# A change to a kernel

A Trainium2 kernel in Tile. Each change is traced through the code before it is run; then its result is given, and at the end why.

## The inputs

From the reference program:

~~~python
kernel_name = 'mk_conv_seq_d2_conv_nhwc96_6575f0'
~~~

The reference program's inputs, by name, type and shape:

~~~text
x: float32 [4, 128, 96, 96]
L0_conv_g_w: float32 [64, 128]
L0_conv_g_b: float32 [64]
L0_conv_theta_w: float32 [64, 128]
L0_conv_theta_b: float32 [64]
L0_conv_phi_w: float32 [64, 128]
L0_conv_phi_b: float32 [64]
L0_conv_W_w: float32 [128, 64]
L0_conv_W_b: float32 [128]
L0_conv_bn_gamma: float32 [128]
L0_conv_bn_beta: float32 [128]
L0_conv_bn_mean: float32 [128]
L0_conv_bn_var: float32 [128]
L1_conv_g_w: float32 [64, 128]
L1_conv_g_b: float32 [64]
L1_conv_theta_w: float32 [64, 128]
L1_conv_theta_b: float32 [64]
L1_conv_phi_w: float32 [64, 128]
L1_conv_phi_b: float32 [64]
L1_conv_W_w: float32 [128, 64]
L1_conv_W_b: float32 [128]
L1_conv_bn_gamma: float32 [128]
L1_conv_bn_beta: float32 [128]
L1_conv_bn_mean: float32 [128]
L1_conv_bn_var: float32 [128]
~~~

## The kernel

This version passes the check below.

~~~python
from contextlib import ExitStack
import concourse.bass as bass
import concourse.tile as tile
from concourse import mybir
from concourse.bass import ts
from concourse.masks import make_identity
from concourse._compat import with_exitstack
F32 = mybir.dt.float32
I32 = mybir.dt.int32
AF = mybir.ActivationFunctionType
ALU = mybir.AluOpType
AX = mybir.AxisListType
PSUM = bass.MemoryType.PSUM
P = 128
B, C, CI, H, W = 4, 128, 64, 96, 96
HW = H * W
NK = (H // 2) * (W // 2)
QT = 512
NQ = HW // QT
KT = 128
NKT = NK // KT
GT = 6
CC = 4 * W
MC = 384
NMC = NK // MC
BN_EPS = 1e-5
PARAMS = ["g_w", "g_b", "theta_w", "theta_b", "phi_w", "phi_b", "W_w", "W_b",
          "bn_gamma", "bn_beta", "bn_mean", "bn_var"]
PT = 2 * QT
NP = HW // PT
KB = 2
NB = NKT // KB
J_VISIT, J_NORMALISE, J_PROJECT = 0, (3, 5), (5, 7)
CHUNKS = 6
EXPS = 7
FIRST_GT = 3
WARM = (5, 3)
ORDER = ((0, 0), (1, 0), (0, 1), (2, 0), (1, 1), (3, 0), (2, 1), (3, 1))
SHIFT = 35.0
SUM_MIN, SUM_MAX = 1e-20, 1e30
@with_exitstack
def shifted_blocks(ctx: ExitStack, tc: tile.TileContext, x: bass.AP, layers, out: bass.AP, flag):
    nc = tc.nc
    const = ctx.enter_context(tc.tile_pool(name="const", bufs=1))
    prep = ctx.enter_context(tc.tile_pool(name="prep", bufs=1))
    xp = ctx.enter_context(tc.tile_pool(name="xp", bufs=3))
    kvp = ctx.enter_context(tc.tile_pool(name="kvp", bufs=2))
    work = ctx.enter_context(tc.tile_pool(name="work", bufs=2))
    ps_sc = ctx.enter_context(tc.tile_pool(name="ps_sc", bufs=2, space=PSUM))
    ps_av = ctx.enter_context(tc.tile_pool(name="ps_av", bufs=1, space=PSUM))
    ps_misc = ctx.enter_context(tc.tile_pool(name="ps_misc", bufs=2, space=PSUM))
    engines = {mybir.EngineType.PE, mybir.EngineType.DVE, mybir.EngineType.Activation,
               mybir.EngineType.SP}
    ctx.enter_context(tc.manual_schedule(engines=engines))
    ident = const.tile([P, P], F32, name="ident")
    make_identity(nc, ident)
    eps = const.tile([P, 1], F32, name="eps")
    nc.vector.memset(eps, BN_EPS)
    nshift = const.tile([P, 1], F32, name="nshift")
    nc.vector.memset(nshift, -SHIFT)
    ones = const.tile([P, CI], F32, name="ones")
    nc.vector.memset(ones, 1.0)
    dens = const.tile([P, len(ORDER) * NP], F32, name="dens")
    recs = const.tile([P, len(ORDER) * NP], F32, name="recs")
    for t in (dens, recs):
        nc.vector.memset(t, 0.0)
    def load_x(b, n=6):
        xt = xp.tile([C, HW], F32, tag="x", name=f"x_{b}")
        src = x[b].rearrange("c h w -> c (h w)")
        for i in range(n):
            nc.sync.dma_start(out=xt[:, ts(i, HW // n)], in_=src[:, ts(i, HW // n)])
        return xt
    def as_row(src):
        return src.rearrange("(o c) -> o c", o=1)
    def transposed(src, rows, cols, name, twice=False):
        ps = ps_misc.tile([P, QT], F32, tag="misc", name=f"{name}_ps")
        nc.tensor.transpose(ps[:cols, :rows], src, ident[:rows, :rows])
        t = const.tile([2 * cols if twice else cols, rows], F32, name=name)
        nc.vector.tensor_copy(t[:cols, :], ps[:cols, :rows])
        if twice:
            nc.vector.tensor_copy(t[cols:, :], ps[:cols, :rows])
        return t
    class Layer:
        def __init__(self, l, p):
            self.l, self.p, self.col = l, p, {}
        def load_gphi(self, engines):
            self.gphi_nat = prep.tile([2 * CI, C], F32, name=f"gphi_nat_{self.l}")
            for i, key in enumerate(("g", "phi")):
                engines[i].dma_start(out=self.gphi_nat[ts(i, CI), :], in_=self.p[f"{key}_w"])
        def load_theta(self, engine):
            self.theta_nat = prep.tile([CI, C], F32, name=f"theta_nat_{self.l}")
            engine.dma_start(out=self.theta_nat, in_=self.p["theta_w"])
        def load_W(self, engine):
            self.W_nat = prep.tile([C, CI], F32, name=f"W_nat_{self.l}")
            engine.dma_start(out=self.W_nat, in_=self.p["W_w"])
        def make_std(self):
            self.std = prep.tile([C, 1], F32, name=f"std_{self.l}")
            nc.scalar.activation(self.std, self.col["bn_var"], AF.Sqrt, bias=eps)
        def make_gphi(self):
            self.gphi = transposed(self.gphi_nat, 2 * CI, C, f"gphiT_{self.l}")
        def make_theta(self):
            self.theta = transposed(self.theta_nat, CI, C, f"thetaT_{self.l}")
        def make_scale(self):
            self.inv = prep.tile([C, 1], F32, name=f"inv_{self.l}")
            nc.vector.reciprocal(self.inv, self.std)
            nc.vector.tensor_mul(self.inv, self.inv, self.col["bn_gamma"])
            self.W_bn = prep.tile([C, CI], F32, name=f"W_bn_{self.l}")
            nc.vector.tensor_scalar(self.W_bn, self.W_nat, self.inv, None, ALU.mult)
        def make_W(self):
            self.W = transposed(self.W_bn, C, CI, f"WT_{self.l}", twice=True)
        def make_shift(self):
            ps = ps_misc.tile([P, QT], F32, tag="misc", name=f"shift_ps_{self.l}")
            nc.tensor.matmul(
                ps[:, :1], lhsT=self.W[:CI, :], rhs=self.col["g_b"][:CI, :],
                start=True, stop=True,
            )
            shift = const.tile([C, 1], F32, name=f"shift_{self.l}")
            nc.vector.tensor_sub(shift, self.col["W_b"], self.col["bn_mean"])
            nc.vector.scalar_tensor_tensor(
                shift, shift, self.inv, self.col["bn_beta"], op0=ALU.mult, op1=ALU.add
            )
            nc.vector.tensor_add(shift, shift, ps[:, :1])
            self.shift = shift
    def columns(wanted, name, engine):
        rows = prep.tile([len(wanted), C], F32, name=f"rows_{name}")
        for i, (w, key) in enumerate(wanted):
            n = w.p[key].shape[0]
            for h in range(C // n):
                engine.dma_start(out=rows[i : i + 1, ts(h, n)], in_=as_row(w.p[key]))
        def make():
            cols = transposed(rows, len(wanted), C, f"cols_{name}")
            for i, (w, key) in enumerate(wanted):
                w.col[key] = cols[:, i : i + 1]
        return make
    class Block:
        def __init__(self, xt, w, store, name):
            self.xt, self.w, self.store, self.name = xt, w, store, name
        def begin_keys(self, gt):
            name, self.gt = self.name, gt
            self.gphi = kvp.tile([P, NK], F32, tag="gphi", name=f"gphi_{name}", bufs=1)
            self.phi = kvp.tile([P, NK], F32, tag="phi", name=f"phi_{name}")
            self.gT = kvp.tile([P, NKT, CI], F32, tag="gT", name=f"gT_{name}")
            self.centre = kvp.tile([P, 1], F32, tag="centre", name=f"centre_{name}")
        def products(self, r, ps):
            for h in range(2):
                nc.tensor.matmul(
                    ps[ts(h, CI), :CC], lhsT=self.w.gphi[:, ts(h, CI)],
                    rhs=self.xt[:, ts(r, CC)], start=True, stop=True,
                )
        def pool(self, r, ps):
            nc.vector.tensor_reduce(
                self.gphi[:, ts(r, CC // 4)].rearrange("p (h w) -> p h w", w=W // 2),
                ps[:, :CC].rearrange("p (h a w b) -> p h w a b", a=2, b=2, w=W // 2),
                AX.XY,
                ALU.max,
            )
        def pooled(self, r):
            ps = ps_misc.tile([P, QT], F32, tag="misc", name=f"gphi_ps_{self.name}_{r}")
            self.products(r, ps)
            self.pool(r, ps)
        def pooled_2(self, r):
            ps = ps_sc.tile([P, PT], F32, tag="sc", name=f"gphi_ps_{self.name}_{r}")
            for step in (self.products, self.pool):
                for c in range(2):
                    step(r + c, ps[:, ts(c, QT)])
        def spread_phi(self, i):
            gphi, phi, centre, n = self.gphi, self.phi, self.centre, self.gt * KT
            keys = ts(i, n)
            if i == 0:
                nc.vector.tensor_reduce(centre[CI:, :], gphi[CI:, keys], AX.X, ALU.add)
                nc.vector.tensor_scalar(centre[CI:, :], centre[CI:, :], -1.0 / n, None, ALU.mult)
            nc.scalar.activation(
                phi[CI:, keys], gphi[CI:, keys], AF.Identity, bias=centre[CI:, :]
            )
            nc.scalar.copy(phi[:CI, keys], phi[CI:, keys])
        def spread_g(self, i):
            gt = self.gt
            ps = ps_misc.tile([P, QT], F32, tag="misc", name=f"gT_ps_{self.name}_{i}")
            for j in range(gt):
                nc.tensor.transpose(
                    ps[:, ts(j, CI)], self.gphi[:CI, ts(i * gt + j, KT)], ident[:CI, :CI]
                )
            nc.vector.tensor_copy(
                self.gT[:, ts(i, gt), :],
                ps[:, : gt * CI].rearrange("p (t c) -> p t c", c=CI),
            )
        def spread(self, i):
            self.spread_phi(i)
            self.spread_g(i)
        def chunk_steps(self, i):
            return [lambda r=r: self.pooled(r) for r in range(i * CHUNKS, (i + 1) * CHUNKS)]
    class Pair:
        def __init__(self, blk, p, number):
            self.blk, self.p, self.number = blk, p, number
            self.name = f"{blk.name}_{p}"
            self.es = {}
            self.last = number == len(ORDER) * NP - 1
        def theta(self, ps):
            for h in range(2):
                nc.tensor.matmul(
                    ps[ts(h, CI), :], lhsT=self.blk.w.theta,
                    rhs=self.blk.xt[:, ts(2 * self.p + h, QT)], start=True, stop=True,
                )
        def take_theta(self, ps):
            self.th = work.tile([P, QT], F32, tag="theta", name=f"theta_{self.name}", bufs=3)
            nc.scalar.activation(self.th, ps, AF.Identity, bias=self.blk.w.col["theta_b"])
        def scores(self, k):
            ps = ps_sc.tile([P, PT], F32, tag="sc", name=f"sc_{self.name}_{k}")
            for c in range(2):
                for h in range(2):
                    nc.tensor.matmul(
                        ps[ts(c, CI), ts(h, QT)],
                        lhsT=self.blk.phi[ts(h, CI), ts(2 * k + c, CI)],
                        rhs=self.th[ts(h, CI), :], start=True, stop=True,
                    )
            e = work.tile([P, PT], F32, tag="exp", name=f"exp_{self.name}_{k}", bufs=EXPS)
            nc.scalar.activation(e, ps, AF.Exp, bias=nshift)
            self.es[k] = e
            if k == 1:
                self.sum = work.tile([P, PT], F32, tag="sum", name=f"sum_{self.name}", bufs=3)
                nc.vector.tensor_add(self.sum, self.es[0], e)
            elif k > 1 and not (self.last and k == NKT - 1):
                nc.vector.tensor_add(self.sum, self.sum, e)
        def values(self, k):
            if k == 0:
                self.av = ps_av.tile([P, PT], F32, tag="av", name=f"av_{self.name}")
            e = self.es[k]
            for h in range(2):
                for r in range(2):
                    nc.tensor.matmul(
                        self.av[ts(h, CI), ts(r, QT)], lhsT=self.blk.gT[ts(r, CI), k, :],
                        rhs=e[ts(r, CI), ts(h, QT)],
                        start=(k == 0), stop=(k == NKT - 1),
                    )
            if k == NKT - 1 and not self.last:
                self.halves = work.tile([P, PT], F32, tag="halves", name=f"halves_{self.name}")
                nc.scalar.copy(self.halves, self.av)
        def denominators(self, ps):
            parts = [self.sum, self.es[NKT - 1]] if self.last else [self.sum]
            for i, part in enumerate(parts):
                for h in range(2):
                    nc.tensor.matmul(
                        ps[ts(h, CI), :], lhsT=ones, rhs=part[:, ts(h, QT)],
                        start=(i == 0), stop=(i == len(parts) - 1),
                    )
        def inverses(self, src):
            for i in range(QT // P):
                nc.vector.reciprocal(self.rc[:, ts(i, P)], src[:, ts(i, P)])
        def take_denominators(self, ps):
            n = self.number
            self.rc = self.sum[:, :QT]
            nc.scalar.activation(self.rc, ps, AF.Identity, accum_out=dens[:, n : n + 1])
        def note(self, to):
            n = self.number
            nc.scalar.activation(to, self.rc, AF.Identity, accum_out=recs[:, n : n + 1])
        def add_halves(self):
            self.y = self.halves[:, :QT]
            nc.vector.tensor_add(self.y, self.y, self.halves[:, QT:])
        def normalise(self):
            nc.vector.tensor_mul(self.y, self.y, self.rc)
        def project(self):
            pss = []
            for h in range(2):
                pss.append(ps_misc.tile([P, QT], F32, tag="misc", name=f"W_ps_{self.name}_{h}"))
            for c in range(2):
                for h in range(2):
                    nc.tensor.matmul(
                        pss[h][ts(c, CI), :], lhsT=self.blk.w.W[ts(h, CI), ts(c, CI)],
                        rhs=self.y[ts(h, CI), :], start=True, stop=True,
                    )
            for h in range(2):
                dst = self.blk.xt[:, ts(2 * self.p + h, QT)]
                nc.vector.scalar_tensor_tensor(
                    dst, pss[h], self.blk.w.shift, dst, op0=ALU.add, op1=ALU.add
                )
            if self.blk.store is not None:
                cols = ts(self.p, PT)
                nc.sync.dma_start(out=self.blk.store[:, cols], in_=self.blk.xt[:, cols])
        def finish(self, den, check, result):
            n = QT // 2
            halves = work.tile([P, PT], F32, tag="halves", name=f"halves_{self.name}")
            y, half = halves[:, :QT], halves[:, QT:]
            nc.scalar.copy(half, self.av[:, QT:])
            nc.vector.tensor_add(y, self.av[:, :QT], half)
            for i in range(2):
                nc.vector.tensor_mul(y[:, ts(i, n)], y[:, ts(i, n)], self.rc[:, ts(i, n)])
            nc.scalar.activation(
                self.th, den, AF.Identity, accum_out=dens[:, self.number : self.number + 1]
            )
            self.note(self.th)
            pss = [
                ps_sc.tile([P, PT], F32, tag="sc", name=f"W_ps_{self.name}_{i}") for i in range(2)
            ]
            for i in range(2):
                for c in range(2):
                    for h in range(2):
                        nc.tensor.matmul(
                            pss[i][ts(c, CI), h * QT : h * QT + n],
                            lhsT=self.blk.w.W[ts(h, CI), ts(c, CI)],
                            rhs=y[ts(h, CI), ts(i, n)], start=True, stop=True,
                        )
            check()
            for i in range(2):
                for h in range(2):
                    first = (2 * self.p + h) * QT + i * n
                    dst = self.blk.xt[:, first : first + n]
                    nc.vector.scalar_tensor_tensor(
                        dst, pss[i][:, h * QT : h * QT + n], self.blk.w.shift, dst,
                        op0=ALU.add, op1=ALU.add,
                    )
                    nc.sync.dma_start(out=self.blk.store[:, first : first + n], in_=dst)
                if i == 0:
                    result()
    class Two:
        def __init__(self, one, two):
            self.both = (one, two)
        def denominators(self, ps):
            for i, pair in enumerate(self.both):
                for h in range(2):
                    nc.tensor.matmul(
                        ps[ts(2 * i + h, 32), :], lhsT=ones[:, :32],
                        rhs=pair.sum[:, ts(h, QT)], start=True, stop=True,
                    )
        def take_denominators(self, ps):
            self.both[0].take_denominators(ps)
            self.rc = self.both[0].rc
        def invert(self):
            self.both[0].inverses(self.rc)
            for i, pair in enumerate(self.both):
                pair.add_halves()
                pair.rc = pair.halves[:, QT:]
                for h in range(2):
                    for n in range(2):
                        nc.sync.dma_start(
                            out=pair.rc[ts(2 * h + n, 32), :], in_=self.rc[ts(2 * i + h, 32), :]
                        )
        def note(self):
            n = self.both[0].number
            nc.scalar.activation(self.rc, self.rc, AF.Identity, accum_out=recs[:, n : n + 1])
    ws = [Layer(l, p) for l, p in enumerate(layers)]
    ws[0].load_gphi((nc.scalar, nc.sync))
    xs = {0: load_x(0, 12)}
    ws[0].load_theta(nc.scalar)
    first_cols = columns(
        [(ws[0], "theta_b"), (ws[0], "bn_var"), (ws[1], "bn_var")], "first", nc.scalar
    )
    nc.scalar.preload_act_table(AF.Sqrt)
    rest = ("bn_gamma", "bn_beta", "bn_mean", "W_b", "g_b")
    other_cols = columns(
        [(w, key) for w in ws for key in rest] + [(ws[1], "theta_b")], "other", nc.sync
    )
    ws[0].load_W(nc.sync)
    ws[1].load_gphi((nc.sync, nc.sync))
    ws[1].load_theta(nc.sync)
    ws[1].load_W(nc.sync)
    blocks = []
    for b, l in ORDER:
        store = out[b].rearrange("c h w -> c (h w)") if l else None
        blocks.append(Block(None, ws[l], store, f"{b}_{l}"))
    def begin(n, gt=GT):
        blocks[n].xt = xs[ORDER[n][0]]
        blocks[n].begin_keys(gt)
    pairs = [Pair(blk, p, n * NP + p) for n, blk in enumerate(blocks) for p in range(NP)]
    total = len(pairs) * NB
    def visit(q, steps):
        two = Two(pairs[q - 2], pairs[q - 1]) if q > 1 else None
        later = pairs[q + 1 : q + 3]
        steps = list(steps)
        chunks = len(steps) > 1
        if chunks:
            for step in steps[:2]:
                step()
            ps = ps_sc.tile([P, PT], F32, tag="sc", name=f"den_theta_ps_{q}")
            den, room = ps[:, :QT], ps[:, QT:]
        else:
            den = ps_misc.tile([P, QT], F32, tag="misc", name=f"den_ps_{q}")
            room = ps_sc.tile([P, PT], F32, tag="sc", name=f"theta_ps_{q}_0")[:, :QT]
        if two:
            two.denominators(den)
        later[0].theta(room)
        if two:
            two.take_denominators(den)
        later[0].take_theta(room)
        if chunks:
            steps[2]()
        if len(later) > 1:
            room = ps_sc.tile([P, PT], F32, tag="sc", name=f"theta_ps_{q}_1")[:, :QT]
            later[1].theta(room)
            later[1].take_theta(room)
        for step in steps[3 if chunks else 0 :]:
            step()
        if two:
            two.invert()
        return two
    warm = ps_av.tile([P, PT], F32, tag="av", name="warm_ps")
    def busy(n):
        for i in range(n):
            nc.tensor.matmul(warm[:, :P], lhsT=ident, rhs=ident, start=True, stop=True)
    begin(0, FIRST_GT)
    b0 = blocks[0]
    busy(WARM[0])
    ws[0].make_gphi()
    busy(WARM[1])
    ws[0].make_theta()
    b0.pooled(0)
    b0.pooled(1)
    first_cols()
    for w in ws:
        w.make_std()
    nc.scalar.preload_act_table(AF.Exp)
    b0.pooled_2(2)
    th = ps_sc.tile([P, PT], F32, tag="sc", name="theta_ps_0")[:, :QT]
    pairs[0].theta(th)
    pairs[0].take_theta(th)
    b0.spread_phi(0)
    b0.pooled(4)
    b0.pooled(5)
    b0.pooled_2(6)
    b0.spread_phi(1)
    b0.spread_g(0)
    xs[1] = load_x(1)
    between = {0: 8, 1: 12, 3: 16, 4: 20}
    after = {
        0: [lambda: b0.spread_g(1)],
        1: [lambda: b0.spread_phi(2), lambda: b0.spread_g(2)],
        2: [lambda: b0.spread_phi(3), lambda: b0.spread_g(3)],
        4: [lambda: b0.spread_phi(4), lambda: b0.spread_g(4)],
        5: [lambda: b0.spread_phi(5), lambda: b0.spread_g(5)],
        6: [other_cols, ws[0].make_scale, ws[1].make_scale],
        7: [ws[0].make_W, ws[0].make_shift],
        NB: [ws[1].make_gphi, ws[1].make_theta],
        2 * NB: [ws[1].make_W, ws[1].make_shift],
    }
    keys, begins = {}, {}
    for n in range(1, len(blocks)):
        first = (n - 1) * NP
        first += first % 2 if n > 1 else 2
        for i in range(HW // CC // CHUNKS):
            keys.setdefault(first + 2 * i, [])[:0] = blocks[n].chunk_steps(i)
        begins[first] = n
        for i in range(NKT // GT):
            q = first + 2 * (((i + 1) * GT * KT * 4 // CC - 1) // CHUNKS + 1)
            step = lambda n=n, i=i: blocks[n].spread(i)
            if q < n * NP:
                keys.setdefault(q, []).append(step)
            else:
                after[(n * NP - 1) * NB + J_PROJECT[0]] = [step]
    loads = {4: 2, 31: 3}
    two = None
    for t in range(total + 1):
        if t < total:
            q, j = divmod(t, NB)
            if j == 0 and q in loads:
                xs[loads[q]] = load_x(loads[q])
            for k in range(j * KB, (j + 1) * KB):
                pairs[q].scores(k)
        if t in between:
            b0.pooled(between[t])
            b0.pooled(between[t] + 1)
            b0.pooled_2(between[t] + 2)
        if t:
            q, j = divmod(t - 1, NB)
            if two and q % 2 == 0 and j in J_PROJECT:
                two.both[J_PROJECT.index(j)].project()
            if q == len(pairs) - 1 and j == J_PROJECT[1]:
                pairs[-2].project()
            if t <= total:
                for k in range(j * KB, (j + 1) * KB):
                    pairs[q].values(k)
            if q == len(pairs) - 1 and j == J_VISIT:
                den = ps_misc.tile([P, QT], F32, tag="misc", name="den_ps")
                pairs[-2].denominators(den)
                pairs[-2].take_denominators(den)
                pairs[-2].inverses(pairs[-2].rc)
                pairs[-2].add_halves()
            if two and q % 2 == 0 and j in J_NORMALISE:
                if j == J_NORMALISE[0]:
                    two.note()
                two.both[J_NORMALISE.index(j)].normalise()
            if q == len(pairs) - 1 and j == J_NORMALISE[0]:
                pairs[-2].note(pairs[-2].rc)
                pairs[-2].normalise()
            if t == total - 1:
                den = ps_misc.tile([P, QT], F32, tag="misc", name="den_last_ps")
                pairs[-1].denominators(den)
                pairs[-1].rc = pairs[-1].sum[:, :QT]
                pairs[-1].inverses(den)
            if q % 2 == 0 and j == J_VISIT:
                if q in begins:
                    begin(begins[q])
                two = visit(q, keys.pop(q, []))
        for step in after.pop(t, []):
            step()
    assert not keys and not after
    good = const.tile([P, 2], F32, name="good")
    count = const.tile([1, 2], F32, name="count")
    good_ps = ps_misc.tile([P, QT], F32, tag="misc", name="good_ps")
    def check():
        for i, (sums, limit) in enumerate(((dens, SUM_MAX), (recs, 1.0 / SUM_MIN))):
            nc.vector.tensor_reduce(good[:, i : i + 1], sums, AX.X, ALU.add)
            nc.vector.tensor_scalar(good[:, i : i + 1], good[:, i : i + 1], limit, None, ALU.is_le)
        nc.tensor.matmul(good_ps[:1, :2], lhsT=ones[:, :1], rhs=good, start=True, stop=True)
    def result():
        nc.vector.tensor_reduce(count[:, 0:1], good_ps[:1, :2], AX.X, ALU.add)
        nc.vector.tensor_scalar(count[:, 1:2], count[:, 0:1], 2.0 * P, None, ALU.is_lt)
        nc.vector.tensor_copy(flag, count[:, 1:2])
    pairs[-1].finish(den, check, result)
@with_exitstack
def general_blocks(ctx: ExitStack, tc: tile.TileContext, x: bass.AP, layers, out: bass.AP):
    nc = tc.nc
    const = ctx.enter_context(tc.tile_pool(name="const", bufs=1))
    prep = ctx.enter_context(tc.tile_pool(name="prep", bufs=2))
    xp = ctx.enter_context(tc.tile_pool(name="xp", bufs=2))
    yp = ctx.enter_context(tc.tile_pool(name="yp", bufs=1))
    kvp = ctx.enter_context(tc.tile_pool(name="kvp", bufs=2))
    work = ctx.enter_context(tc.tile_pool(name="work", bufs=3))
    ps_max = ctx.enter_context(tc.tile_pool(name="ps_max", bufs=3, space=PSUM))
    ps_sc = ctx.enter_context(tc.tile_pool(name="ps_sc", bufs=2, space=PSUM))
    ps_av = ctx.enter_context(tc.tile_pool(name="ps_av", bufs=2, space=PSUM))
    ps_misc = ctx.enter_context(tc.tile_pool(name="ps_misc", bufs=1, space=PSUM))
    ident = const.tile([P, P], F32, name="ident")
    make_identity(nc, ident)
    eps = const.tile([P, 1], F32, name="eps")
    nc.vector.memset(eps, BN_EPS)
    def load_x(b):
        xt = xp.tile([C, HW], F32, tag="x", name=f"x_{b}")
        src = x[b].rearrange("c h w -> c (h w)")
        n = 6
        for i in range(n):
            nc.sync.dma_start(out=xt[:, ts(i, HW // n)], in_=src[:, ts(i, HW // n)])
        return xt
    def as_column(src):
        return src.rearrange("(c o) -> c o", o=1)
    def column(src, name):
        t = const.tile([src.shape[0], 1], F32, name=name)
        nc.scalar.dma_start(out=t, in_=as_column(src))
        return t
    def transposed(src, rows, cols, name):
        ps = ps_misc.tile([P, QT], F32, tag="misc", name=f"{name}_ps")
        nc.tensor.transpose(ps[:cols, :rows], src, ident[:rows, :rows])
        t = const.tile([cols, rows], F32, name=name)
        nc.vector.tensor_copy(t, ps[:cols, :rows])
        return t
    def load_layer(l, p):
        w = {}
        for name, pair in (("theta", ("theta", "theta")), ("gphi", ("g", "phi"))):
            nat = prep.tile([2 * CI, C], F32, tag="wnat", name=f"{name}_nat_{l}")
            bias = const.tile([2 * CI, 1], F32, name=f"{name}_b_{l}")
            for i, key in enumerate(pair):
                nc.scalar.dma_start(out=nat[ts(i, CI), :], in_=p[f"{key}_w"])
                nc.scalar.dma_start(out=bias[ts(i, CI), :], in_=as_column(p[f"{key}_b"]))
            w[name] = transposed(nat, 2 * CI, C, f"{name}T_{l}")
            w[f"{name}_b"] = bias
        W_b = column(p["W_b"], f"W_b_{l}")
        gamma = column(p["bn_gamma"], f"gamma_{l}")
        beta = column(p["bn_beta"], f"beta_{l}")
        mean = column(p["bn_mean"], f"mean_{l}")
        var = column(p["bn_var"], f"var_{l}")
        std = const.tile([C, 1], F32, name=f"std_{l}")
        nc.scalar.activation(std, var, AF.Sqrt, bias=eps)
        inv = const.tile([C, 1], F32, name=f"inv_{l}")
        nc.vector.reciprocal(inv, std)
        nc.vector.tensor_mul(inv, inv, gamma)
        shift = const.tile([C, 1], F32, name=f"shift_{l}")
        nc.vector.tensor_sub(shift, W_b, mean)
        nc.vector.scalar_tensor_tensor(shift, shift, inv, beta, op0=ALU.mult, op1=ALU.add)
        w["shift"] = shift
        W_nat = prep.tile([C, CI], F32, tag="Wnat", name=f"W_nat_{l}")
        nc.scalar.dma_start(out=W_nat, in_=p["W_w"])
        W_bn = prep.tile([C, CI], F32, tag="Wbn", name=f"W_bn_{l}")
        nc.vector.tensor_scalar(W_bn, W_nat, inv, None, ALU.mult)
        w["W"] = transposed(W_bn, C, CI, f"WT_{l}")
        return w
    def keys_and_values(xt, w, name):
        gphi = kvp.tile([P, NK], F32, tag="gphi", name=f"gphi_{name}")
        phi1 = kvp.tile([CI + 1, NK], F32, tag="phi1", name=f"phi1_{name}")
        gT = kvp.tile([P, NKT, 2 * CI], F32, tag="gT", name=f"gT_{name}")
        nc.gpsimd.memset(phi1[CI:, :], 1.0)
        nc.gpsimd.memset(gT[:, :, CI:], 1.0)
        def pooled(r):
            ps = ps_sc.tile([P, QT], F32, tag="sc", name=f"gphi_ps_{name}_{r}")
            nc.tensor.matmul(
                ps[:, :CC], lhsT=w["gphi"], rhs=xt[:, ts(r, CC)], start=True, stop=True
            )
            full = work.tile([P, CC], F32, tag="full", name=f"full_{name}_{r}")
            nc.scalar.activation(full, ps[:, :CC], AF.Identity, bias=w["gphi_b"])
            half = work.tile([P, CC // 2], F32, tag="half", name=f"half_{name}_{r}")
            fv = full.rearrange("p (n d) -> p n d", d=2)
            nc.vector.tensor_max(half, fv[:, :, 0], fv[:, :, 1])
            hv = half.rearrange("p (h d w) -> p h d w", d=2, w=W // 2)
            nc.vector.tensor_max(
                gphi[:, ts(r, CC // 4)].rearrange("p (h w) -> p h w", w=W // 2),
                hv[:, :, 0],
                hv[:, :, 1],
            )
        def spread(i):
            keys = ts(i, GT * KT)
            nc.scalar.copy(phi1[:CI, keys], gphi[CI:, keys])
            ps = ps_max.tile([P, QT], F32, tag="mx", name=f"gT_ps_{name}_{i}")
            for j in range(GT):
                nc.tensor.transpose(
                    ps[:, ts(j, CI)], gphi[:CI, ts(i * GT + j, KT)], ident[:CI, :CI]
                )
            nc.vector.tensor_copy(
                gT[:, ts(i, GT), :CI],
                ps[:, : GT * CI].rearrange("p (t c) -> p t c", c=CI),
            )
        per = GT * KT * 4 // CC
        for r in range(HW // CC):
            pooled(r)
            if r % per == 0 and r:
                spread(r // per - 1)
        spread(NKT // GT - 1)
        return gphi, phi1, gT
    def stage1(xt, w, phis, name):
        th = work.tile([P, QT], F32, tag="theta", name=f"theta_{name}")
        mx = work.tile([P, QT // P, NMC], F32, tag="mxs", name=f"mx_{name}")
        nm = work.tile([P, QT // P], F32, tag="nm", name=f"nm_{name}")
        def theta():
            ps = ps_misc.tile([P, QT], F32, tag="misc", name=f"theta_ps_{name}")
            nc.tensor.matmul(ps, lhsT=w["theta"], rhs=xt, start=True, stop=True)
            nc.scalar.activation(th, ps, AF.Identity, bias=w["theta_b"])
        def pair(a, c):
            pss = []
            for h in range(2):
                ps = ps_max.tile([P, QT], F32, tag="mx", name=f"max_ps_{name}_{a}_{c + h}")
                nc.tensor.matmul(
                    ps[:, :MC],
                    lhsT=th[ts(h, CI), ts(a, P)],
                    rhs=phis[h][ts(h, CI), ts(c + h, MC)],
                    start=True,
                    stop=True,
                )
                pss.append(ps)
            for h in range(2):
                nc.vector.tensor_reduce(
                    mx[:, a, c + h : c + h + 1], pss[h][:, :MC], AX.X, ALU.max
                )
        def negmax():
            nc.vector.tensor_reduce(nm, mx, AX.X, ALU.max, negate=True)
        def row():
            ps = ps_misc.tile([P, QT], F32, tag="misc", name=f"m_ps_{name}")
            for a in range(QT // P):
                nc.tensor.transpose(ps[:1, ts(a, P)], nm[:, a : a + 1], ident)
            nc.scalar.copy(th[CI : CI + 1, :], ps[:1, :])
        steps = {0: theta}
        n = 2
        for a in range(QT // P):
            for c in range(0, NMC, 2):
                steps[n] = lambda a=a, c=c: pair(a, c)
                n += 1
        steps[n] = negmax
        steps[n + 2] = row
        return th, steps
    def finish(av, xt, w, dst, store, name):
        rc = work.tile([CI, QT], F32, tag="rc", name=f"rc_{name}")
        y = work.tile([CI, QT], F32, tag="y", name=f"y_{name}")
        def recip(i):
            nc.vector.reciprocal(rc[:, ts(i, P)], av[CI:, ts(i, P)])
        def norm():
            nc.vector.tensor_mul(y, av[:CI, :], rc)
        def project():
            ps = ps_misc.tile([P, QT], F32, tag="misc", name=f"W_ps_{name}")
            nc.tensor.matmul(ps, lhsT=w["W"], rhs=y, start=True, stop=True)
            nc.vector.scalar_tensor_tensor(
                dst, ps, w["shift"], xt, op0=ALU.add, op1=ALU.add
            )
            if store is not None:
                nc.sync.dma_start(out=store, in_=dst)
        steps = {i: (lambda i=i: recip(i)) for i in range(QT // P)}
        steps[QT // P] = norm
        steps[QT // P + 2] = project
        return steps
    def run(steps):
        for s in sorted(steps):
            steps[s]()
    def stage2(th, phi1, gT, hooks, name):
        av = ps_av.tile([P, QT], F32, tag="av", name=f"av_{name}")
        es = {}
        def scores(k):
            ps = ps_sc.tile([P, QT], F32, tag="sc", name=f"sc_{name}_{k}")
            nc.tensor.matmul(
                ps, lhsT=phi1[:, ts(k, KT)], rhs=th[: CI + 1, :], start=True, stop=True
            )
            e = work.tile([P, QT], F32, tag="exp", name=f"exp_{name}_{k}", bufs=4)
            nc.scalar.activation(e, ps, AF.Exp)
            es[k] = e
        scores(0)
        for k in range(NKT):
            if k + 1 < NKT:
                scores(k + 1)
            for steps in hooks:
                if k in steps:
                    steps[k]()
            nc.tensor.matmul(
                av, lhsT=gT[:, k, :], rhs=es.pop(k), start=(k == 0), stop=(k == NKT - 1)
            )
        return av
    def block(xt, w, yt, store, name):
        gphi, phi1, gT = keys_and_values(xt, w, name)
        phis = (phi1, gphi)
        th, first = stage1(xt[:, ts(0, QT)], w, phis, f"{name}_0")
        run(first)
        ending = {}
        for i in range(NQ):
            tag = f"{name}_{i}"
            hooks = [ending]
            nxt = None
            if i + 1 < NQ:
                nxt, steps = stage1(xt[:, ts(i + 1, QT)], w, phis, f"{name}_{i + 1}")
                hooks.append(steps)
            av = stage2(th, phi1, gT, hooks, tag)
            if yt is not None:
                dst, to = yt[:, ts(i, QT)], None
            else:
                dst = work.tile([C, QT], F32, tag="out", name=f"out_{tag}")
                to = store[:, ts(i, QT)]
            ending = finish(av, xt[:, ts(i, QT)], w, dst, to, tag)
            th = nxt
        run(ending)
    xt = load_x(0)
    ws = [load_layer(l, p) for l, p in enumerate(layers)]
    for b in range(B):
        nxt = load_x(b + 1) if b + 1 < B else None
        yt = yp.tile([C, HW], F32, tag="y1", name=f"y1_{b}")
        block(xt, ws[0], yt, None, f"{b}_0")
        block(yt, ws[1], None, out[b].rearrange("c h w -> c (h w)"), f"{b}_1")
        xt = nxt
def nonlocal_blocks(tc: tile.TileContext, x: bass.AP, layers, out: bass.AP):
    with tc.tile_pool(name="flag", bufs=1) as pool:
        flag = pool.tile([1, 1], I32, name="flag")
        shifted_blocks(tc, x, layers, out, flag)
        bad = tc.nc.values_load(flag[0:1, 0:1])
        with tc.If(bad > 0):
            general_blocks(tc, x, layers, out)
_INS = ["x"] + [f"L{l}_conv_{p}" for l in range(2) for p in PARAMS]
_OUTS = [((B, C, H, W), "float32")]
def kernel(**inputs):
    import numpy as _np
    import concourse.bacc as _bacc
    import concourse.tile as _tile
    from concourse import mybir as _mybir
    from concourse.bass_utils import run_bass_kernel_spmd as _run
    nc = _bacc.Bacc("TRN2", target_bir_lowering=False, num_devices=1)
    arrays, args = {}, {}
    for name in _INS:
        a = _np.ascontiguousarray(inputs[name])
        arrays[f"in_{name}_dram"] = a
        args[name] = nc.dram_tensor(f"in_{name}_dram", a.shape, _mybir.dt.from_np(a.dtype), kind="ExternalInput").ap()
    outs = []
    for i, (shape, dtype) in enumerate(_OUTS):
        dt = _mybir.dt.from_np(_np.dtype(dtype))
        outs.append(nc.dram_tensor(f"out_{i}_dram", shape, dt, kind="ExternalOutput").ap())
    layers = [{p: args[f"L{l}_conv_{p}"] for p in PARAMS} for l in range(2)]
    with _tile.TileContext(nc) as tc:
        nonlocal_blocks(tc, args["x"], layers, outs[0])
    r = _run(nc, [arrays], core_ids=[0])
    got = tuple(r.results[0][f"out_{i}_dram"] for i in range(len(_OUTS)))
    return got[0]
~~~

## The check

Each version is built for the chip and then run in the instruction-level simulator with its race detector on. The run must end, and the outputs must be finite and agree with the reference within bounds. A version can fail by a data race, a semaphore race, a deadlock, NaN or inf, wrong values, a read of memory that it has not written, or a refusal by the build. The simulator fills memory that was never written with NaN and refuses most reads of bytes that still belong to an earlier tile. Tile gives a tile its slot at its first write; tiles of one tag take their slots in the order in which the code first writes them, while other ready work may be reordered; a deadlock over slots is found when the kernel is built. The race detector takes semaphore waits and drains, with what follows from them, as order. Queue order serves between TensorE's matmuls and transposes, except in the row-tile case below; on another engine it does not order a compute instruction's write after an earlier compute instruction's read, whatever the distance. It also counts as data races, when nothing orders them, two engines on one PSUM bank and 32-partition quadrant, reads included; two matmuls from different row tiles of one tiling mode into one bank and quadrant; and two Pool instructions in which different Q7 cores both read or both write the same 16 partitions, the cores being counted from each operand's start partition. A wait on an engine's compute instruction covers its earlier compute instructions. Most reads of SBUF or PSUM bytes last written under another tensor's name are refused, padding included.

## Change 1, to the kernel above

~~~diff
--- before.py
+++ after.py
@@ -30,11 +30,11 @@
 NP = HW // PT
 KB = 2
 NB = NKT // KB
-J_VISIT, J_NORMALISE, J_PROJECT = 0, (3, 5), (5, 7)
-CHUNKS = 6
 EXPS = 7
 FIRST_GT = 3
 WARM = (5, 3)
+CYCLE = 2 * NB
+CHUNK_SLOTS = (1, 13, 15, 17)
 ORDER = ((0, 0), (1, 0), (0, 1), (2, 0), (1, 1), (3, 0), (2, 1), (3, 1))
 SHIFT = 35.0
 SUM_MIN, SUM_MAX = 1e-20, 1e30
@@ -132,6 +132,15 @@
             for i, (w, key) in enumerate(wanted):
                 w.col[key] = cols[:, i : i + 1]
         return make
+    def two_banks(name):
+        return [ps_misc.tile([P, QT], F32, tag="misc", name=f"{name}_{i}") for i in range(2)]
+    def crosswise(part, take):
+        def half(step):
+            for c in range(2):
+                for i in range(2):
+                    out, lhsT, rhs = part(i, ts(i ^ step, CI), c)
+                    nc.tensor.matmul(out, lhsT=lhsT, rhs=rhs, start=step == 0, stop=step == 1)
+        return (lambda: half(0)), (lambda: half(1)), take
     class Block:
         def __init__(self, xt, w, store, name):
             self.xt, self.w, self.store, self.name = xt, w, store, name
@@ -174,21 +183,27 @@
             )
             nc.scalar.copy(phi[:CI, keys], phi[CI:, keys])
         def spread_g(self, i):
-            gt = self.gt
-            ps = ps_misc.tile([P, QT], F32, tag="misc", name=f"gT_ps_{self.name}_{i}")
-            for j in range(gt):
-                nc.tensor.transpose(
-                    ps[:, ts(j, CI)], self.gphi[:CI, ts(i * gt + j, KT)], ident[:CI, :CI]
-                )
-            nc.vector.tensor_copy(
-                self.gT[:, ts(i, gt), :],
-                ps[:, : gt * CI].rearrange("p (t c) -> p t c", c=CI),
-            )
+            tiles = ts(i, self.gt)
+            g = self.gphi[:CI, :].rearrange("p (t k) -> p t k", k=KT)
+            for k in range(KT // 32):
+                for c in range(CI // 32):
+                    nc.vector.transpose(
+                        self.gT[ts(k, 32), tiles, ts(c, 32)], g[ts(c, 32), tiles, ts(k, 32)]
+                    )
         def spread(self, i):
             self.spread_phi(i)
             self.spread_g(i)
-        def chunk_steps(self, i):
-            return [lambda r=r: self.pooled(r) for r in range(i * CHUNKS, (i + 1) * CHUNKS)]
+        def chunks(self, r):
+            pss = two_banks(f"gphi_ps_{self.name}_{r}")
+            def part(i, rows, c):
+                return (
+                    pss[i][ts(c, CI), :CC], self.w.gphi[rows, ts(c, CI)],
+                    self.xt[rows, ts(r + i, CC)],
+                )
+            def take():
+                for i in range(2):
+                    self.pool(r + i, pss[i])
+            return crosswise(part, take)
     class Pair:
         def __init__(self, blk, p, number):
             self.blk, self.p, self.number = blk, p, number
@@ -217,7 +232,7 @@
             nc.scalar.activation(e, ps, AF.Exp, bias=nshift)
             self.es[k] = e
             if k == 1:
-                self.sum = work.tile([P, PT], F32, tag="sum", name=f"sum_{self.name}", bufs=3)
+                self.sum = work.tile([P, PT], F32, tag="sum", name=f"sum_{self.name}")
                 nc.vector.tensor_add(self.sum, self.es[0], e)
             elif k > 1 and not (self.last and k == NKT - 1):
                 nc.vector.tensor_add(self.sum, self.sum, e)
@@ -243,13 +258,18 @@
                         ps[ts(h, CI), :], lhsT=ones, rhs=part[:, ts(h, QT)],
                         start=(i == 0), stop=(i == len(parts) - 1),
                     )
-        def inverses(self, src):
-            for i in range(QT // P):
+        def inverses(self, src, pieces=range(QT // P)):
+            for i in pieces:
                 nc.vector.reciprocal(self.rc[:, ts(i, P)], src[:, ts(i, P)])
-        def take_denominators(self, ps):
-            n = self.number
-            self.rc = self.sum[:, :QT]
-            nc.scalar.activation(self.rc, ps, AF.Identity, accum_out=dens[:, n : n + 1])
+        def take_denominators(self, ps, to):
+            n, self.rc = self.number, to
+            nc.scalar.activation(to, ps, AF.Identity, accum_out=dens[:, n : n + 1])
+        def move(self, folded):
+            i = self.number % 2
+            nc.sync.dma_start(out=folded[ts(i, CI), :], in_=self.sum[ts(1 - i, CI), :])
+        def fold(self, folded):
+            here = ts(self.number % 2, CI)
+            nc.vector.tensor_add(folded[here, :], folded[here, :], self.sum[here, :])
         def note(self, to):
             n = self.number
             nc.scalar.activation(to, self.rc, AF.Identity, accum_out=recs[:, n : n + 1])
@@ -258,20 +278,19 @@
             nc.vector.tensor_add(self.y, self.y, self.halves[:, QT:])
         def normalise(self):
             nc.vector.tensor_mul(self.y, self.y, self.rc)
-        def project(self):
-            pss = []
-            for h in range(2):
-                pss.append(ps_misc.tile([P, QT], F32, tag="misc", name=f"W_ps_{self.name}_{h}"))
+        def multiply(self):
+            self.pss = two_banks(f"W_ps_{self.name}")
             for c in range(2):
                 for h in range(2):
                     nc.tensor.matmul(
-                        pss[h][ts(c, CI), :], lhsT=self.blk.w.W[ts(h, CI), ts(c, CI)],
+                        self.pss[h][ts(c, CI), :], lhsT=self.blk.w.W[ts(h, CI), ts(c, CI)],
                         rhs=self.y[ts(h, CI), :], start=True, stop=True,
                     )
+        def add(self):
             for h in range(2):
                 dst = self.blk.xt[:, ts(2 * self.p + h, QT)]
                 nc.vector.scalar_tensor_tensor(
-                    dst, pss[h], self.blk.w.shift, dst, op0=ALU.add, op1=ALU.add
+                    dst, self.pss[h], self.blk.w.shift, dst, op0=ALU.add, op1=ALU.add
                 )
             if self.blk.store is not None:
                 cols = ts(self.p, PT)
@@ -311,32 +330,31 @@
                     nc.sync.dma_start(out=self.blk.store[:, first : first + n], in_=dst)
                 if i == 0:
                     result()
-    class Two:
-        def __init__(self, one, two):
-            self.both = (one, two)
-        def denominators(self, ps):
-            for i, pair in enumerate(self.both):
-                for h in range(2):
+    def denominators(both, folded):
+        pss = two_banks(f"den_ps_{both[0].name}")
+        def make():
+            for h in range(2):
+                for i in range(2):
                     nc.tensor.matmul(
-                        ps[ts(2 * i + h, 32), :], lhsT=ones[:, :32],
-                        rhs=pair.sum[:, ts(h, QT)], start=True, stop=True,
+                        pss[i][ts(h, CI), :], lhsT=ones[ts(i, CI), :],
+                        rhs=folded[ts(i, CI), ts(h, QT)], start=True, stop=True,
                     )
-        def take_denominators(self, ps):
-            self.both[0].take_denominators(ps)
-            self.rc = self.both[0].rc
-        def invert(self):
-            self.both[0].inverses(self.rc)
-            for i, pair in enumerate(self.both):
-                pair.add_halves()
-                pair.rc = pair.halves[:, QT:]
-                for h in range(2):
-                    for n in range(2):
-                        nc.sync.dma_start(
-                            out=pair.rc[ts(2 * h + n, 32), :], in_=self.rc[ts(2 * i + h, 32), :]
-                        )
-        def note(self):
-            n = self.both[0].number
-            nc.scalar.activation(self.rc, self.rc, AF.Identity, accum_out=recs[:, n : n + 1])
+        def take():
+            for i in range(2):
+                both[i].take_denominators(pss[i], both[i].halves[:, QT:])
+        return make, None, take
+    def thetas(both):
+        pss = two_banks(f"theta_ps_{both[0].name}")
+        def part(i, rows, c):
+            pair = both[i]
+            return (
+                pss[i][ts(c, CI), :], pair.blk.w.theta[rows, :],
+                pair.blk.xt[rows, ts(2 * pair.p + c, QT)],
+            )
+        def take():
+            for i in range(2):
+                both[i].take_theta(pss[i])
+        return crosswise(part, take)
     ws = [Layer(l, p) for l, p in enumerate(layers)]
     ws[0].load_gphi((nc.scalar, nc.sync))
     xs = {0: load_x(0, 12)}
@@ -362,36 +380,6 @@
         blocks[n].begin_keys(gt)
     pairs = [Pair(blk, p, n * NP + p) for n, blk in enumerate(blocks) for p in range(NP)]
     total = len(pairs) * NB
-    def visit(q, steps):
-        two = Two(pairs[q - 2], pairs[q - 1]) if q > 1 else None
-        later = pairs[q + 1 : q + 3]
-        steps = list(steps)
-        chunks = len(steps) > 1
-        if chunks:
-            for step in steps[:2]:
-                step()
-            ps = ps_sc.tile([P, PT], F32, tag="sc", name=f"den_theta_ps_{q}")
-            den, room = ps[:, :QT], ps[:, QT:]
-        else:
-            den = ps_misc.tile([P, QT], F32, tag="misc", name=f"den_ps_{q}")
-            room = ps_sc.tile([P, PT], F32, tag="sc", name=f"theta_ps_{q}_0")[:, :QT]
-        if two:
-            two.denominators(den)
-        later[0].theta(room)
-        if two:
-            two.take_denominators(den)
-        later[0].take_theta(room)
-        if chunks:
-            steps[2]()
-        if len(later) > 1:
-            room = ps_sc.tile([P, PT], F32, tag="sc", name=f"theta_ps_{q}_1")[:, :QT]
-            later[1].theta(room)
-            later[1].take_theta(room)
-        for step in steps[3 if chunks else 0 :]:
-            step()
-        if two:
-            two.invert()
-        return two
     warm = ps_av.tile([P, PT], F32, tag="av", name="warm_ps")
     def busy(n):
         for i in range(n):
@@ -431,67 +419,106 @@
         NB: [ws[1].make_gphi, ws[1].make_theta],
         2 * NB: [ws[1].make_W, ws[1].make_shift],
     }
-    keys, begins = {}, {}
+    keys, spreads = {}, {}
     for n in range(1, len(blocks)):
-        first = (n - 1) * NP
-        first += first % 2 if n > 1 else 2
-        for i in range(HW // CC // CHUNKS):
-            keys.setdefault(first + 2 * i, [])[:0] = blocks[n].chunk_steps(i)
-        begins[first] = n
-        for i in range(NKT // GT):
-            q = first + 2 * (((i + 1) * GT * KT * 4 // CC - 1) // CHUNKS + 1)
-            step = lambda n=n, i=i: blocks[n].spread(i)
-            if q < n * NP:
-                keys.setdefault(q, []).append(step)
+        lo = (n - 1) * NP * NB if n > 1 else CYCLE
+        slots = [t for t in range(lo, n * NP * NB - 4) if t % CYCLE in CHUNK_SLOTS]
+        items = HW // CC // 2
+        for i in range(items):
+            keys[slots[i * (len(slots) - 1) // (items - 1)]] = (n, i)
+    loads = {4 * NB + 4: 2, 31 * NB + 4: 3}
+    late = len(pairs) - 2
+    folded, gone = None, []
+    for t in range(total + 1):
+        q, s = 2 * (t // CYCLE), t % CYCLE
+        even, odd = pairs[q : q + 2] if t < total else (None, None)
+        item, steps = (None, None, None), []
+        if t in keys:
+            n, i = keys[t]
+            if i == 0:
+                begin(n)
+            item = blocks[n].chunks(2 * i)
+            if i % 4 == 3:
+                spreads[t + 2] = lambda n=n, i=i: blocks[n].spread(i // 4)
+        elif t < total and s == 5:
+            if q < late:
+                item = thetas(pairs[q + 1 : q + 3])
             else:
-                after[(n * NP - 1) * NB + J_PROJECT[0]] = [step]
-    loads = {4: 2, 31: 3}
-    two = None
-    for t in range(total + 1):
+                ps = ps_misc.tile([P, QT], F32, tag="misc", name="theta_ps_last")
+                item = (lambda: odd.theta(ps)), None, (lambda: odd.take_theta(ps))
+        elif gone and s == 3:
+            item = denominators(gone, folded)
+        elif gone and s in (8, 11):
+            pair = gone[s // 11]
+            item = pair.multiply, None, pair.add
         if t < total:
-            q, j = divmod(t, NB)
-            if j == 0 and q in loads:
-                xs[loads[q]] = load_x(loads[q])
+            now, j = divmod(t, NB)
+            if s == 0 and q:
+                pairs[q - 1].move(folded)
+                gone = pairs[q - 2 : q]
+            if s == NB and q < late:
+                folded = work.tile([P, PT], F32, tag="folded", name=f"folded_{q}", bufs=1)
+                even.move(folded)
+            if t in loads:
+                xs[loads[t]] = load_x(loads[t])
             for k in range(j * KB, (j + 1) * KB):
-                pairs[q].scores(k)
+                pairs[now].scores(k)
         if t in between:
             b0.pooled(between[t])
             b0.pooled(between[t] + 1)
             b0.pooled_2(between[t] + 2)
+        if item[0]:
+            item[0]()
+        if gone and s in (9, 12):
+            gone[s // 12].note(gone[s // 12].rc)
         if t:
-            q, j = divmod(t - 1, NB)
-            if two and q % 2 == 0 and j in J_PROJECT:
-                two.both[J_PROJECT.index(j)].project()
-            if q == len(pairs) - 1 and j == J_PROJECT[1]:
-                pairs[-2].project()
-            if t <= total:
-                for k in range(j * KB, (j + 1) * KB):
-                    pairs[q].values(k)
-            if q == len(pairs) - 1 and j == J_VISIT:
-                den = ps_misc.tile([P, QT], F32, tag="misc", name="den_ps")
-                pairs[-2].denominators(den)
-                pairs[-2].take_denominators(den)
-                pairs[-2].inverses(pairs[-2].rc)
-                pairs[-2].add_halves()
-            if two and q % 2 == 0 and j in J_NORMALISE:
-                if j == J_NORMALISE[0]:
-                    two.note()
-                two.both[J_NORMALISE.index(j)].normalise()
-            if q == len(pairs) - 1 and j == J_NORMALISE[0]:
-                pairs[-2].note(pairs[-2].rc)
-                pairs[-2].normalise()
-            if t == total - 1:
-                den = ps_misc.tile([P, QT], F32, tag="misc", name="den_last_ps")
-                pairs[-1].denominators(den)
-                pairs[-1].rc = pairs[-1].sum[:, :QT]
-                pairs[-1].inverses(den)
-            if q % 2 == 0 and j == J_VISIT:
-                if q in begins:
-                    begin(begins[q])
-                two = visit(q, keys.pop(q, []))
+            before, j = divmod(t - 1, NB)
+            for k in range(j * KB, (j + 1) * KB):
+                pairs[before].values(k)
+        if item[1]:
+            item[1]()
+        if item[2]:
+            item[2]()
+        if t < total:
+            if gone:
+                one, two = gone
+                if s == 1:
+                    two.fold(folded)
+                    two.add_halves()
+                if s in (4, 5):
+                    one.inverses(one.rc, ((0, 1), (2, 3))[s - 4])
+                if s == 6:
+                    one.normalise()
+                if s in (6, 7, 8):
+                    two.inverses(two.rc, ((0,), (1, 2), (3,))[s - 6])
+                if s == 9:
+                    two.normalise()
+            if s == 10:
+                even.add_halves()
+            if s == 12 and q < late:
+                even.fold(folded)
+            if q == late:
+                if s == 10:
+                    den = ps_misc.tile([P, QT], F32, tag="misc", name="den_ps")
+                    even.denominators(den)
+                    even.take_denominators(den, even.sum[:, :QT])
+                    even.inverses(even.rc)
+                if s == 13:
+                    even.note(even.rc)
+                    even.normalise()
+                if s == 15:
+                    even.multiply()
+                    even.add()
+        if t == total - 1:
+            den = ps_misc.tile([P, QT], F32, tag="misc", name="den_last_ps")
+            pairs[-1].denominators(den)
+            pairs[-1].rc = pairs[-1].sum[:, :QT]
+            pairs[-1].inverses(den)
+        if t in spreads:
+            spreads.pop(t)()
         for step in after.pop(t, []):
             step()
-    assert not keys and not after
+    assert not spreads and not after
     good = const.tile([P, 2], F32, name="good")
     count = const.tile([1, 2], F32, name="count")
     good_ps = ps_misc.tile([P, QT], F32, tag="misc", name="good_ps")
~~~

### Trace

1. The hunks in order.
- Constants: `J_*` and `CHUNKS` go. `CYCLE` = 18 and `CHUNK_SLOTS` come. There are 72 pairs, `total` = 648, `late` = 70.
- `two_banks` takes both `misc` slots. `crosswise` accumulates K = 128 as two 64-row matmuls into one PSUM tile.
- `spread_g` becomes VectorE 32×32 transposes from `gphi` to `gT`, with no PSUM. `chunks` uses `crosswise`.
- `sum` drops from 3 slots to 2.
- `take_denominators` gets a target. `move` (DMA) and `fold` write the new tag `folded`.
- `project` splits into `multiply` and `add`.
- `Two` gives way to `denominators` and `thetas`; `visit` goes.
- The main loop is rescheduled by `s = t % 18`.

2. Row tiles in `crosswise`. The rows are `ts(i ^ step, CI)` and the bank is `pss[i]`. In `thetas`, `half(0)` writes `pss[0][0:64]` and `pss[0][64:128]` from SBUF partitions 0-63, and `pss[1]` from partitions 64-127. `half(1)` swaps them: `pss[0]` from 64-127, `pss[1]` from 0-63. The Trainium skill, page "TensorE: Matmul & The Clock Gate", says the row position of a tile follows the start partition of `lhsT` and `rhs`. So each bank and quadrant is written first by row tile 0 and then by row tile 64, or the reverse, both in the 64×64 mode.

3. Does a wait order `half(1)` after `half(0)`? The first use is t = 5: `thetas(pairs[1:3])`. The TensorE stream is `scores(10)`, `scores(11)`, `half(0)`, `values(8)`, `values(9)`, `half(1)`.
- `values(8)` and `values(9)` wait on `exp_8` and `exp_9`. Those waited on the scores of t = 4, which were issued before `half(0)`, so they cover nothing of it.
- `av` was taken at k = 0, so no slot wait falls here.
- `half(1)` reads `theta` and `xt`, both ready long before. Its slots were given at `half(0)`.
- No other engine reads `pss` until `take()`, which comes after `half(1)`.

Tile gives two TensorE instructions queue order only, and the check does not accept queue order across row tiles. The Trainium skill, page "PSUM — Partial Sum Buffer", says that different row tiles cannot use one bank at once and that software must synchronise them. The `values` matmuls in between add distance, not a wait. The two writes to `theta_ps_0_1_0` are unordered by the check's rule.

4. The same pattern in `chunks`. At t = 19 (s = 1), `values(0)` takes a new `av` slot and waits on the `halves` copy of t = 18, which covers TensorE work older than `half(0)`. At s = 13, 15 and 17 only older `exp` waits lie between the halves. The conflict repeats at every chunk item and at every s = 5 up to q = 68. At q = 70 `odd.theta(ps)` uses all 128 rows, a single row tile.

5. Accumulation bits. `start=step == 0` is set for c = 0 (partitions 0-63) and c = 1 (64-127), which are different quadrants, so neither clears the other's bits. The matmuls in between target `av`. The sums themselves come out right.

6. `denominators` and `multiply`. `pss[i]` is written only from rows `ts(i, CI)`, and `self.pss[h]` only from rows `ts(h, CI)`: one row tile per bank. Slot reuse passes through the ScalarE or VectorE reader, which is a semaphore wait.

7. `folded`. At s = 9 the even pair, whose scores ended at s = 8, moves `sum[64:128]` to `folded[0:64]`, and s = 12 adds `sum[0:64]`. At the next s = 0 the odd pair moves `sum[0:64]` to `folded[64:128]`, and s = 1 adds `sum[64:128]`. Both inputs of `fold` start on the same partition. s = 3 reads all 128 rows, all written. The one slot is free again before s = 9. At q = 70, `folded_68` is finished and no new one is made.

8. Slots.
- `sum`, 2 slots: pair q writes at s = 0 into the slot of q − 2, last read at s = 12 of the previous cycle. The odd pair writes at s = 9 into a slot last read at s = 1. Pair 71 takes the slot of 69 while 70 keeps its own.
- `halves`, 2 slots: the even copy at s = 9 needs the slot of `gone[0]`, read by `multiply` at s = 8 and `note` at s = 9. The `note` line stands before `values` in the loop, so ScalarE does not block itself.
- `theta`, 3 slots: q, q + 1 and q + 2 are live at s = 5.
- `misc`: each item is made and taken within one t. At t = 647 `den_last_ps` holds one slot and `good_ps` gets the other.

No cycle forms. SBUF loses 4096 bytes of `sum` and gains 4096 of `folded`.

9. `rc` in `halves[:, QT:]`. `add_halves` reads that half at s = 10 (even) and s = 1 (odd), before ScalarE overwrites it at s = 3. The inverses cover pieces 0-3 at s = 4, 5 and at s = 6, 7, 8, ahead of `normalise` at s = 6 and s = 9.

10. Key schedule.
- n = 1: 13 slots from 19 to 73; `i * 12 // 11` gives 0..10 and 12, all distinct. The last spread is at 75, and the block starts at 81.
- n = 2: 17 slots from 85 to 157; the last spread is at 159, before 162. Pair 8 adds into `x_0` at t = 98, and its columns from 8192 are first read by i = 10 at t = 143.
- n = 7: pairs 52 and 53 add at 494 and 497, while the items before that read only the first columns.
- `spread(i // 4)` follows 8 chunks of 96 keys, which is 768 = `GT * KT`.
- `x_3` loads at 283, after the last add into `x_0` at 260.
- n = 3 first writes `gphi` at 163, after the reads at 159.

11. `nc.vector.transpose`. Input `g[32c.., tiles, 32k..]` holds channel by key, output `gT[32k.., tiles, 32c..]` holds key by channel. The loops cover 4 × 2 blocks, all of `gT`. The Trainium skill, page "VectorE: DVE Perf Modes", gives this path as 32×32 blocks into SBUF, which fits each block. On a three-dimensional operand with different start quadrants the Trainium skill does not say whether the builder accepts it. A refusal is possible but not shown by any printed line.

12. Weighing. Slots, coverage and arithmetic close in steps 5 to 10. A refusal of the transpose would come first but is only possible. The row-tile conflict of steps 2 to 4 holds on every schedule and is first met at t = 5 in `thetas`. It would vanish only if a wait were generated between the halves, which the stated behaviour of Tile excludes. The forecast is a PSUM data race between `half(0)` and `half(1)`.

Verdict before the run: it fails with a data race (chance of passing: 24 in 100).

### Result

The version failed with a data race.

~~~text
PsumBankConflict: PSUM bank conflict (core 0): PE WRITE(theta_ps_0_0_1_0_445) and the earlier PE WRITE(theta_ps_0_0_1_0_445) both use PSUM bank 7, partitions 0-31, and nothing orders them: the earlier instruction is PE instruction #142 and engine PE is only synchronized with PE instructions through #125. PSUM collision: two Tensor Engine matmuls from different row tiles (stationary operands at SBUF partitions 0 and 64, tiling mode 64x64) write the same PSUM bank quadrant (partitions 0-63 and 0-63) without ordering. The PE array runs different row tiles of one tiling mode concurrently; on trn2 this is NRT error 1004 (PSUM_COLLISION) at 4 or more fp32 columns per matmul and silently wrong sums at 1-2 columns.
Prior Instruction I-463 :  PE Matmult out=[dt.float32@theta_ps_0_0_1_0_445_set:[[512, 64], [1, 512]]] in=[dt.float32@x_0_103_set+1024:[[9216, 64], [1, 512]], dt.float32@thetaT_0_167_set:[[64, 64], [1, 64]]] start_tensor_calc=True stop_tensor_calc=False tile_size=(64, 64) tile_position=(0, 0) 
Current Instruction I-475 :  PE Matmult out=[dt.float32@theta_ps_0_0_1_0_445_set:[[512, 64], [1, 512]]] in=[dt.float32@x_0_103_set+590848:[[9216, 64], [1, 512]], dt.float32@thetaT_0_167_set+4096:[[64, 64], [1, 64]]] start_tensor_calc=False stop_tensor_calc=True tile_size=(64, 64) tile_position=(64, 0) 
~~~

## Trying a fix

Steps 2 and 3 found this fault. The message's I-463, at tile position (0, 0), and I-475, at (64, 0), are `half(0)` and `half(1)` of `crosswise`, both writing theta_ps_0_0_1_0_445 in bank 7; PE is synchronized only through #125, short of #142. Each bank needs one row tile.

~~~diff
--- before.py
+++ after.py
@@ -136,9 +136,8 @@
         return [ps_misc.tile([P, QT], F32, tag="misc", name=f"{name}_{i}") for i in range(2)]
     def crosswise(part, take):
-        def half(step):
+        def half(i):
             for c in range(2):
-                for i in range(2):
-                    out, lhsT, rhs = part(i, ts(i ^ step, CI), c)
-                    nc.tensor.matmul(out, lhsT=lhsT, rhs=rhs, start=step == 0, stop=step == 1)
+                out, lhsT, rhs = part(i, slice(0, P), c)
+                nc.tensor.matmul(out, lhsT=lhsT, rhs=rhs, start=True, stop=True)
         return (lambda: half(0)), (lambda: half(1)), take
     class Block:
~~~

Each output of `thetas` and `chunks` becomes one matmul over all 128 rows, with bank 0 before `values` and bank 1 after it, so no bank sees two row tiles. The contraction stays complete, and the `misc` tiles keep their order of first writes and their two slots. `denominators` and `multiply` already use one row tile per bank. The remaining risk is a hidden fault after t = 5, in `folded`, the reused `halves` or the transposes, none of which recounting shows. Chance of passing: 85 in 100.

The patched version passed the check.

The run confirms the patch; it was not run on a chip. It cures the fault: each `crosswise` bank gets 128-row matmuls only, in `thetas` and `chunks` alike. It gives up the 64-row split and its accumulation, keeping the schedule. "Each bank needs one row tile" is too strong: a wait between the halves would do. "no bank sees two row tiles" holds only while one tile occupies the bank; later tiles wait for its reader.

## Why change 1 failed

The rule stands in the message and in the Trainium skill, page "PSUM — Partial Sum Buffer": matmuls from different row tiles of one tiling mode may not use one bank and quadrant at once, and software must synchronise them. Before the change, `products` and `theta` contracted all 128 rows in one matmul, so no second row tile wrote there.

Harm on a chip is unsettled: a collision needs overlap in time, and eleven matmuls lie between this pair.

The trace in hindsight. Step 3 decided it, on step 2: no wait between `half(0)` and `half(1)` at t = 5 reaches `half(0)`.

Step 3 misnames the tile: "`theta_ps_0_1_0`" is `theta_ps_0_0_1_0`, since `both[0].name` is `0_0_1`.

The doubt in step 11 is settled for the build and the simulator: the three-dimensional `nc.vector.transpose` was accepted, and the patched version keeps it; that says nothing about the chip. The repeat in `chunks` claimed in step 4 was not reached, as the check stopped at t = 5; the patched version changes both through `crosswise`.

To carry over. When two matmuls of one tiling mode write one PSUM bank and quadrant from different row tiles, as the halves of a split accumulation can, look for an explicit TensorE drain between them, or for a semaphore chain from a TensorE matmul or transpose issued no earlier than the first matmul to a TensorE instruction issued no later than the second. Matmuls in between that wait only on older work do not order the two for the check.
